# A change to a kernel

A Trainium2 kernel in Tile for eight cores. Each change is traced through the code before it is run; then its result is given, and at the end why.

## The inputs

From the reference program:

~~~python
kernel_name = 'mk_conv_preact_d2_conv_nchw256_8f5d54'
~~~

The reference program's inputs, by name, type and shape, before any split over the cores:

~~~text
x: bfloat16 [8, 256, 56, 56]
L0_conv_w1: bfloat16 [128, 256]
L0_conv_b1: bfloat16 [128]
L0_conv_w2: bfloat16 [3136, 128]
L0_conv_b2: bfloat16 [3136]
L1_conv_weight: bfloat16 [256, 256, 3, 3]
L1_conv_bias: bfloat16 [256]
L1_conv_ln_weight: bfloat16 [256]
L1_conv_ln_bias: bfloat16 [256]
~~~

## The kernel

This version passes the check below.

~~~python
import numpy as np
from concourse import mybir
import concourse.bass as bass
from concourse.libnrt import PhysicalAddress, get_dma_mask_from_physical, logical_to_physical_core_id
BF = mybir.dt.bfloat16
F16 = mybir.dt.float16
F32 = mybir.dt.float32
ALU = mybir.AluOpType
ACT = mybir.ActivationFunctionType
AX = mybir.AxisListType
PAIRS = [("H", ki, kj) for ki in range(7) for kj in (0, 2, 4)] + [("V", ki, 6) for ki in (0, 2, 4, 6)]
NPAIR = len(PAIRS)
Y0 = [0, 16, 32, 48, 56]
NCHUNK = 4
MAXR = 16
HR = 8
def input_shard_spec():
    ax = ("core_a", "core_b", "hbm")
    return {"x": (ax, None, None, None), "L1_conv_weight": (ax, None, None, None)}
def _consts():
    p = np.arange(128)
    ind1 = ((p[:, None] // 4) == ((p[None, :] % 64) // 2)).astype(np.float32) / 25088.0
    indx = ((p[:, None] // 4) == (p[None, :] // 4)).astype(np.float32) / 25088.0
    ind2 = (((p[:, None] % 64) // 2) == ((p[None, :] % 64) // 2)).astype(np.float32) / 25088.0
    ident = np.eye(128, dtype=np.float32)
    ones = np.ones((128, 128), np.float32)
    return np.concatenate([ind1, indx, ind2, ident, ones], axis=1)
def _constb():
    import ml_dtypes
    p = np.arange(128)
    ident = np.eye(128, dtype=np.float32)
    sel = ((p[:, None] % 64) == np.arange(64)[None, :]).astype(np.float32)
    return np.concatenate([ident, sel], axis=1).astype(ml_dtypes.bfloat16)
def _rows(kind, ki, c):
    kis = [ki] if kind == "H" or ki == 6 else [ki, ki + 1]
    lo = min(max(0, 3 - k) for k in kis)
    hi = max(min(56, 59 - k) for k in kis)
    return max(lo, Y0[c]) - Y0[c], min(hi, Y0[c + 1]) - Y0[c]
def _cols(kind, kj):
    if kind == "H":
        return (2, 56) if kj == 0 else (0, 56)
    return (0, 54)
ORDER = [10, 6, 7, 8, 9, 11, 12, 13, 14] + [0, 1, 2, 3, 4, 5] + [15, 16, 17, 18, 19, 20] + [21, 22, 23, 24]
R0 = 19
T_XN = [1000, 2700, 4400]
T_DELTA, T_TERN, T_COMB = 56000, 58000, 60000
T_MM = [None, 83000, 121000]
EXTRAS = sorted([(T_XN[0], 600), (T_XN[1], 600), (T_XN[2], 600), (T_DELTA, 350), (T_TERN, 800), (T_COMB, 1300),
                 (T_MM[1], 2000), (T_MM[2], 3100)])
def _plan():
    dve, pool = 0.0, 0.0
    todo = [[k for k in range(NPAIR)] for _ in range(NCHUNK)]
    ev = []
    ex = list(EXTRAS)
    def cost(c, k):
        kind, ki, kj = PAIRS[ORDER[k]]
        r0, r1 = _rows(kind, ki, c)
        c0, c1 = _cols(kind, kj) if k else (0, 56)
        return 4 * (r1 - r0) * (c1 - c0)
    c = 0
    while c < NCHUNK:
        if not todo[c]:
            c += 1
            continue
        while ex and dve >= ex[0][0]:
            dve += ex.pop(0)[1]
        left = sum(cost(c, k) for k in todo[c])
        if pool <= dve:
            cc, kk = c, None
            if todo[c][0] != 0:
                kk = todo[c][0]
                end = dve + (left - cost(c, kk)) / 1.92
                if pool + cost(c, kk) * 1.965 > end + 300:
                    kk = None
            if kk is None and c + 1 < NCHUNK and todo[c][0] != 0:
                cc = c + 1
                kk = todo[cc][1] if todo[cc][0] == 0 else todo[cc][0]
            if kk is not None:
                d = cost(cc, kk) * 1.965 + 30
                ev.append((pool, pool + d, "P", cc, kk, 0, 4))
                pool += d
                todo[cc].remove(kk)
                continue
            if c + 1 == NCHUNK:
                k = todo[c].pop(0)
                d = 75 + 0.75 * cost(c, k) / 1.92
                ev.append((dve, dve + d, "D", c, k, 0, 3))
                st = max(pool, dve)
                pool = st + 30 + 0.25 * cost(c, k) * 1.965
                ev.append((st + 1, pool, "P", c, k, 3, 4))
                dve += d
                continue
        k = todo[c].pop(0)
        d = 75 + cost(c, k) / 1.92
        ev.append((dve, dve + d, "D", c, k, 0, 4))
        dve += d
    return ev
def kernel(tc, ins, outs):
    nc = tc.nc
    out = outs[0]
    x = ins["x"][0].rearrange("c h w -> c (h w)")
    mult, add, sub, mx_, mn_ = ALU.mult, ALU.add, ALU.subtract, ALU.max, ALU.min
    ET = mybir.EngineType
    import contextlib
    stack = contextlib.ExitStack()
    with stack:
        keep = stack.enter_context(tc.sbuf_pool(name="keep", bufs=1))
        small = keep
        cst = keep.tile([128, 640], F32, name="cst")
        cstb = keep.tile([128, 192], BF, name="cstb")
        table = nc.inline_tensor(_consts())
        tableb = nc.inline_tensor(_constb())
        XS = keep.tile([128, 2, 3136], BF, name="XS", tag="xs_x1")
        gx = keep.tile([128, 1], F32, name="gx")
        gall = keep.tile([128, 8], F32, name="gall")
        ind1, indx, ind2 = cst[:, 0:128], cst[:, 128:256], cst[:, 256:384]
        identf, ones = cst[:, 384:512], cst[:, 512:640]
        ident, sel = cstb[:, 0:128], cstb[:, 128:192]
        l0 = contextlib.ExitStack()
        lp = l0.enter_context(tc.sbuf_pool(name="lp", bufs=1))
        psl = l0.enter_context(tc.psum_pool(name="psl", bufs=1))
        def wtile(dt=F32):
            n = 512 if dt == F32 else 1024
            return psl.tile([128, 2, n], dt, name="wps", tag="wps", bufs=2)
        w1n = lp.tile([128, 256], BF, name="w1n")
        w2n = keep.tile([128, 6272], BF, name="w2nt", tag="w2_wa")[0:64].rearrange("p (a b) -> p a b", a=49)
        b2t = lp.tile([128, 49], BF, name="b2t")
        b1t = lp.tile([128, 1], BF, name="b1t")
        b2f = lp.tile([128, 25], F32, name="b2f")
        b1f = lp.tile([128, 1], F32, name="b1f")
        xr = keep.tile([128, 6144], BF, name="xrt", tag="xr_w")[:, 0:4 * (R0 * 56 + 2)].rearrange("p (s q) -> p s q", s=4)
        H = lp.tile([128, 4, 62, 62], BF, name="H")
        V = lp.tile([128, 4, 62, 62], BF, name="V")
        XN = lp.tile([128, 2, 56, 62], BF, name="XN")
        w2T = lp.tile([128, NPAIR, 128], BF, name="w2T")
        w1T = lp.tile([128, 2, 128], BF, name="w1T")
        junk = lp.tile([128, 1792], BF, name="junk")
        sq1 = small.tile([128, 2, 16], F32, name="sq1")
        mxa = lp.tile([128, 2, 896], BF, name="mxa")
        mna = lp.tile([128, 2, 896], BF, name="mna")
        wloc = lp.tile([128, 2, 32, 9], BF, name="wloc")
        wgt = lp.tile([128, 2, 32, 9], BF, name="wgt")
        wlt = lp.tile([128, 2, 32, 9], BF, name="wlt")
        w02 = lp.tile([128, 2, 3, 32], BF, name="w02")
        wP = keep.tile([128, 2, 3, 4, 32], BF, name="wP")
        ga = keep.tile([128, 1], F32, name="ga")
        gaall = keep.tile([128, 8], F32, name="gaall")
        wabs = small.tile([128, 2], F32, name="wabs")
        lnw_b = small.tile([128, 3, 2], BF, name="lnw_b")
        lnw = small.tile([128, 3, 2], F32, name="lnw")
        xs_src = x.rearrange("(p t) q -> p (t q)", t=2)
        XSf = XS[:].rearrange("p t q -> p (t q)")
        w2g = ins["L0_conv_w2"].rearrange("(g p) r -> g p r", p=49)
        b2g = ins["L0_conv_b2"].rearrange("(g p) -> g p", p=49)
        xg = x.rearrange("(g s) q -> g s q", s=4)
        wv = ins["L1_conv_weight"].rearrange("o (g h s) a b -> h s g o (a b)", h=2, s=2)
        L = R0 * 56
        with tc.manual_schedule(engines={ET.SP, ET.Activation, ET.DVE, ET.Pool}):
            nc.scalar.preload_act_table_set("sqrt_and_others")
            for i in range(7):
                eng = nc.scalar if i in (1, 3) else nc.sync
                eng.dma_start(out=XSf[:, i * 896:(i + 1) * 896], in_=xs_src[:, i * 896:(i + 1) * 896])
                if i == 3:
                    nc.scalar.dma_start(out=cst[:, 0:256], in_=table[:, 0:256])
                    nc.scalar.dma_start(out=cstb[:, 0:192], in_=tableb[:, 0:192])
                    nc.scalar.dma_start(out=w1n[:], in_=ins["L0_conv_w1"][:, :])
            nc.sync.dma_start(out=w2n[:, 14:35], in_=w2g[:, 14:35])
            nc.sync.dma_start(out=xr[0:64, :, 1:1 + L], in_=xg[:, :, 0:L])
            nc.sync.dma_start(out=xr[64:128, :, 0:L], in_=xg[:, :, 0:L])
            nc.sync.dma_start(out=b1t[:], in_=ins["L0_conv_b1"].rearrange("(r o) -> r o", o=1))
            nc.sync.dma_start(out=b2t[0:64], in_=b2g)
            nc.sync.dma_start(out=b2t[64:128, 0:48], in_=b2g[:, 1:49])
            nc.sync.dma_start(out=w2n[:, 0:14], in_=w2g[:, 0:14])
            nc.sync.dma_start(out=w2n[:, 35:49], in_=w2g[:, 35:49])
            nc.sync.dma_start(out=cst[:, 256:640], in_=table[:, 256:640])
            nc.vector.memset(H[:, :, 0:3, :], 0.0)
            nc.vector.memset(H[:, :, 3:3 + R0, 0:3], 0.0)
            nc.vector.memset(H[:, :, 3:3 + R0, 58:62], 0.0)
            nc.vector.memset(H[:, :, 59:62, :], 0.0)
            nc.gpsimd.memset(XN[:, :, :, 0:3], 0.0)
            nc.gpsimd.memset(XN[:, :, :, 59:62], 0.0)
            nc.gpsimd.memset(w2T[:, 24, 64:128], 0.0)
            nc.gpsimd.memset(V[:, :, 0:2, :], 0.0)
            nc.gpsimd.memset(V[0:64, :, 2:3, :], 0.0)
            nc.gpsimd.memset(V[:, :, 59:62, :], 0.0)
            nc.gpsimd.memset(V[64:128, :, 58:59, :], 0.0)
            bst = lp.tile([128, 9, 6], F32, name="bst")
            ast = small.tile([128, 2, 3], F32, name="ast")
            for k, (a, n) in enumerate([(896, 896), (2688, 896), (4928, 448)]):
                seg = XSf[:, a:a + n]
                nc.scalar.activation(junk[:, 0:n], seg, ACT.Identity, accum_out=ast[:, 0, k:k + 1])
                nc.scalar.activation(junk[:, 0:n], seg, ACT.Square, accum_out=ast[:, 1, k:k + 1])
            dsegs = [0, 448, 1792, 2240, 3584, 4032, 4480, 5376, 5824]
            for k, a in enumerate(dsegs):
                nc.vector.bn_stats(bst[:, k, :], XSf[:, a:a + 448])
            mv = small.tile([128, 2], F32, name="mv")
            nc.vector.bn_aggr(mv[:], bst[:].rearrange("p a b -> p (a b)"))
            m2 = small.tile([128, 1], F32, name="m2")
            nc.vector.scalar_tensor_tensor(mv[:, 1:2], mv[:, 0:1], mv[:, 0:1], mv[:, 1:2], mult, add)
            asum = small.tile([128, 2], F32, name="asum")
            st = small.tile([128, 2], F32, name="st")
            nc.vector.tensor_reduce(asum[:], ast[:], AX.X, add)
            nc.vector.scalar_tensor_tensor(st[:], mv[:], 4032.0, asum[:], mult, add)
            tps = wtile(BF)
            for t in range(2):
                nc.tensor.transpose(tps[:, 0, t * 128:(t + 1) * 128], w1n[:, t::2], ident)
            nc.scalar.copy(w1T[:].rearrange("p s r -> p (s r)"), tps[:, 0, 0:256])
            def w2trans(ks):
                tp = wtile(BF)
                tpf = tp[:].rearrange("p a b -> p (a b)")
                for n, k in enumerate(ks):
                    kind, ki, kj = PAIRS[ORDER[k]]
                    for j in range(2):
                        if kind == "V" and ki == 6 and j:
                            continue
                        tap = 7 * ki + kj + j if kind == "H" else 7 * (ki + j) + 6
                        nc.tensor.transpose(tpf[:, n * 128 + j * 64:n * 128 + j * 64 + 64], w2n[:, tap, :], ident[0:64, 0:64])
                N = len(ks) * 128 - (64 if ks[-1] == 24 else 0)
                return tpf[:, 0:N], w2T[:].rearrange("p a b -> p (a b)")[:, ks[0] * 128:ks[0] * 128 + N]
            def tr(ks):
                ta, da = w2trans(ks)
                nc.scalar.copy(da, ta)
            tr(list(range(0, 4)))
            gps = wtile()
            nc.tensor.matmul(gps[:, 0, 0:2], ind1, st[:], start=True, stop=True)
            nc.tensor.matmul(gps[:, 0, 2:4], indx, st[:], start=True, stop=True)
            tr(list(range(4, 9)))
            g1 = small.tile([128, 2, 2], F32, name="g1")
            nc.vector.tensor_copy(g1[:].rearrange("p a b -> p (a b)"), gps[:, 0, 0:4])
            mean1 = g1[:, 0, 0:1]
            var1 = small.tile([128, 2], F32, name="var1")
            nc.vector.tensor_mul(var1[:], g1[:, :, 0], g1[:, :, 0])
            nc.vector.tensor_sub(var1[:], g1[:, :, 1], var1[:])
            nc.vector.tensor_scalar(var1[:], var1[:], 0.0, 1e-5, mx_, add)
            std1 = small.tile([128, 2], F32, name="std1")
            nc.scalar.activation(std1[:], var1[:], ACT.Sqrt)
            rstd1 = small.tile([128, 2], F32, name="rstd1")
            nc.vector.reciprocal(rstd1[:], std1[:])
            nmr1 = small.tile([128, 2], F32, name="nmr1")
            nc.vector.scalar_tensor_tensor(nmr1[:], g1[:, :, 0], -1.0, rstd1[:], mult, mult)
            rp, np_ = rstd1[:, 0:1], nmr1[:, 0:1]
            rx, nx = rstd1[:, 1:2], nmr1[:, 1:2]
            def xn_rows(eng, a, b):
                o = XN[:, :, a:b, 3:59]
                i = XS[:, :, a * 56:b * 56].rearrange("p t (r w) -> p t r w", w=56)
                if eng == "v":
                    nc.vector.tensor_scalar(o, i, rx, nx, mult, add)
                else:
                    nc.scalar.activation(o, i, ACT.Identity, bias=nx, scale=rx)
            NH = [(Y0[c + 1] - Y0[c]) // HR for c in range(NCHUNK)]
            def h_mm(c):
                hps = wtile()
                for hf in range(NH[c]):
                    for t in range(2):
                        for q in range(2):
                            r = Y0[c] + HR * hf
                            nc.tensor.matmul(hps[64 * q:64 * q + 64, hf, 0:448].rearrange("p (r w) -> p r w", w=56), w1T[:, t, 64 * q:64 * q + 64],
                                             XN[:, t, r:r + HR, 3:59], start=(t == 0), stop=(t == 1), skip_group_check=True)
                return hps
            xn_rows("v", 0, 8)
            xn_rows("v", 8, 16)
            src = xr[:, :, 1:1 + L].rearrange("p s (r w) -> p s r w", w=56)
            for s in range(3):
                nc.vector.tensor_scalar(H[:, s, 3:3 + R0, 3:58], src[:, s, :, 0:55], rp, np_, mult, add)
            nc.scalar.activation(H[:, 3, 3:3 + R0, 3:58], src[:, 3, :, 0:55], ACT.Identity, bias=np_, scale=rp)
            src2 = xr[:, :, 0:L].rearrange("p s (r w) -> p s r w", w=56)
            nc.gpsimd.tensor_scalar(H[0:64, :, 3:3 + R0, 58], src[0:64, :, :, 55], rp[0:64], np_[0:64], mult, add)
            nc.gpsimd.tensor_scalar(H[64:128, :, 3:3 + R0, 2], src2[64:128, :, :, 0], rp[64:128], np_[64:128], mult, add)
            nc.gpsimd.tensor_copy(b1f[:], b1t[:])
            nc.gpsimd.tensor_copy(b2f[:, 0:21].rearrange("p (a b) -> p a b", b=3), b2t[:].rearrange("p (a b) -> p a b", b=7)[:, :, 0:6:2])
            nc.gpsimd.tensor_copy(b2f[0:64, 21:25], b2t[0:64, 6:49:14])
            nc.gpsimd.tensor_copy(b2f[64:128, 21:24], b2t[64:128, 12:41:14])
            nc.gpsimd.memset(b2f[64:128, 24:25], 0.0)
            nc.gpsimd.tensor_add(b2f[64:128, 10:11], b2f[64:128, 10:11], std1[64:128, 0:1])
            h_pool = l0.enter_context(tc.sbuf_pool(name="h1", bufs=2))
            def h_ev(c, hps, first=False):
                h1 = h_pool.tile([128, 2, 448], BF, name="h1")
                for hf in range(NH[c]):
                    if first and hf:
                        nc.vector.tensor_scalar(h1[:, hf], hps[:, hf, 0:448], b1f[:], None, add)
                    else:
                        nc.scalar.activation(h1[:, hf], hps[:, hf, 0:448], ACT.Identity, bias=b1f[:])
                return h1
            x1 = keep.tile([128, 2, 3136], BF, name="x1", tag="xs_x1")
            wt_pool = l0.enter_context(tc.sbuf_pool(name="wt", bufs=8))
            pr_pool = l0.enter_context(tc.sbuf_pool(name="pr", bufs=5))
            pg_pool = l0.enter_context(tc.sbuf_pool(name="pg", bufs=2))
            wg_pool = l0.enter_context(tc.sbuf_pool(name="wg", bufs=2))
            plan = _plan()
            wAll = keep.tile([128, 6272], BF, name="wAllt", tag="w2_wa")[:, 0:6144].rearrange("p (r f) -> p r f", r=8)
            wW = keep.tile([128, 6144], BF, name="wWt", tag="xr_w")[:].rearrange("p (o i x j c) -> p o i x j c", o=2, i=2, x=3, j=4)
            h1s = {0: h_ev(0, h_mm(0), True)}
            state = {}
            accs = {}
            def geom(c, k):
                kind, ki, kj = PAIRS[ORDER[k]]
                r0, r1 = _rows(kind, ki, c)
                c0, c1 = _cols(kind, kj)
                return kind, ki, kj, r0, r1, c0, c1
            def halves(r0, r1):
                for hf in range(2):
                    a, b = max(r0, HR * hf), min(r1, HR * hf + HR)
                    if a < b:
                        yield hf, a, b
            def do_wt(e):
                c, k = e[3], e[4]
                kind, ki, kj, r0, r1, c0, c1 = geom(c, k)
                h1 = h1s[c]
                wps = wtile()
                for hf, a, b in halves(r0, r1):
                    for q in range(2):
                        nc.tensor.matmul(wps[64 * q:64 * q + 64, hf, (a - HR * hf) * 56:(b - HR * hf) * 56], w2T[:, k, 64 * q:64 * q + 64],
                                         h1[:, hf, (a - HR * hf) * 56:(b - HR * hf) * 56], start=True, stop=True, skip_group_check=True)
                wt = (wg_pool if e[2] == "P" else wt_pool).tile([128, MAXR, 56], BF, name="wt" + e[2])
                bias = b2f[:, ORDER[k]:ORDER[k] + 1]
                if c == 0 and k == 0:
                    nc.scalar.activation(wt[:, 0:8, :].rearrange("p r w -> p (r w)"), wps[:, 0, 0:448], ACT.Identity, bias=bias)
                    nc.vector.tensor_scalar(wt[:, 8:16, :].rearrange("p r w -> p (r w)"), wps[:, 1, 0:448], bias, None, add)
                elif r0 == 0 and r1 == 16:
                    nc.scalar.activation(wt[:].rearrange("p (a r) w -> p a (r w)", a=2), wps[:, :, 0:448], ACT.Identity, bias=bias)
                else:
                    for hf, a, b in halves(r0, r1):
                        nc.scalar.activation(wt[:, a:b, :].rearrange("p r w -> p (r w)"), wps[:, hf, (a - HR * hf) * 56:(b - HR * hf) * 56], ACT.Identity, bias=bias)
                state[c, k] = wt
            def do_prod(e):
                c, k = e[3], e[4]
                kind, ki, kj, r0, r1, c0, c1 = geom(c, k)
                if k == 0:
                    c0, c1 = 0, 56
                wt = state[c, k]
                on_pool = e[2] == "P"
                s0, s1 = e[5], e[6]
                if s0 == 0:
                    P = (pg_pool if on_pool else pr_pool).tile([128, 4, MAXR, 56], BF, name="pr" + e[2])
                    state[c, k, "p"] = P
                P = state[c, k, "p"]
                plane = H if kind == "H" else V
                y0 = Y0[c]
                eng = nc.gpsimd if on_pool else nc.vector
                eng.tensor_mul(P[:, s0:s1, r0:r1, c0:c1],
                               wt[:, r0:r1, c0:c1][:, None, :, :].broadcast_to([128, s1 - s0, r1 - r0, c1 - c0]),
                               plane[:, s0:s1, y0 + ki + r0:y0 + ki + r1, kj + c0:kj + c1])
            def do_acc(e):
                c, k = e[3], e[4]
                kind, ki, kj, r0, r1, c0, c1 = geom(c, k)
                if k == 0:
                    c0, c1 = 0, 56
                    accs[c] = [[psl.tile([128, 512], F32, name=f"acc{sp}{hf}") for hf in range(NH[c])] for sp in range(2)]
                P = state.pop((c, k, "p"))
                for hf, a, b in halves(r0, r1):
                    for sp in range(2):
                        for h in range(2):
                            dst = accs[c][sp][hf][h * 64:(h + 1) * 64, 0:448].rearrange("p (r w) -> p r w", w=56)
                            nc.tensor.matmul(dst[:, a - HR * hf:b - HR * hf, c0:c1], sel, P[:, 2 * h + sp, a:b, c0:c1],
                                             start=(k == 0), stop=False, skip_group_check=True)
            def xs_(c, a=0, b=None):
                return x1[:, :, Y0[c] * 56:Y0[c + 1] * 56]
            def do_evac(c):
                for hf in range(2):
                    for sp in range(2):
                        o = x1[:, sp, Y0[c] * 56 + hf * 448:Y0[c] * 56 + hf * 448 + 448]
                        nc.scalar.activation(o, accs[c][sp][hf][:, 0:448], ACT.Identity, accum_out=sq1[:, 0, c * 4 + hf * 2 + sp:c * 4 + hf * 2 + sp + 1])
            def do_sq(c):
                nc.scalar.activation(junk[:].rearrange("p (s q) -> p s q", s=2), xs_(c), ACT.Square, accum_out=sq1[:, 1, c:c + 1])
            def halve(T, op, w):
                nc.vector.tensor_tensor(T[:, :, 0:w], T[:, :, 0:w], T[:, :, w:2 * w], op)
            def do_mm(c):
                prev = xs_(0) if c == 1 else None
                for T_, op in ((mxa, mx_), (mna, mn_)):
                    nc.vector.tensor_tensor(T_[:], prev if c == 1 else T_[:], xs_(c), op)
                    if c == 2:
                        halve(T_, op, 448)
            def fill(a, b, part):
                for sh in range(2):
                    s_ = slice(2 * sh, 2 * sh + 2)
                    xf_ = XN[sh::2].rearrange("p t r w -> p t (r w)")[:, :, a * 62:b * 62]
                    def dst(T, lo, off):
                        return T[lo:lo + 64, s_].rearrange("p t r w -> p t (r w)")[:, :, (a + 3) * 62 - off:(b + 3) * 62 - off]
                    if "H" in part:
                        nc.sync.dma_start(out=dst(H, 0, 0), in_=xf_)
                        nc.sync.dma_start(out=dst(H, 64, 1), in_=xf_)
                    if "V" in part:
                        nc.sync.dma_start(out=dst(V, 0, 0), in_=xf_)
                        nc.sync.dma_start(out=dst(V, 64, 62), in_=xf_)
            def prep_w():
                for s in range(2):
                    for h in range(2):
                        nc.sync.dma_start(out=wloc[h * 64:(h + 1) * 64, s], in_=wv[h, s])
                for j, nm in enumerate(("L1_conv_ln_weight", "L1_conv_ln_bias", "L1_conv_bias")):
                    v = ins[nm].rearrange("(g h s) -> h g s", h=2, s=2)
                    for h in range(2):
                        nc.sync.dma_start(out=lnw_b[h * 64:(h + 1) * 64, j, :], in_=v[h])
            dl = small.tile([128, 2], F32, name="dl")
            def gather(dst, src, pattern):
                with tc.collective(replica_groups=[list(range(8))], shared_outs=[dst], sems=1) as cc:
                    inc = cc.remote_dma_broadcast_einops(dst, src, remote_sem=cc.sems[0], repeat=pattern)
                    cc.wait_inc(cc.sems[0], inc, acquire=[dst])
            def wsum():
                nc.scalar.activation(junk[:, 0:576], wloc[:].rearrange("p s o t -> p (s o t)"), ACT.Abs, accum_out=wabs[:, 0:1])
            def wtot():
                dps = wtile()
                nc.tensor.matmul(dps[:, 0, 0:1], ones, wabs[:, 0:1], start=True, stop=True)
                nc.scalar.copy(ga[:], dps[:, 0, 0:1])
            def wdelta():
                nc.vector.tensor_reduce(dl[:, 1:2], gaall[:], AX.X, add)
                nc.vector.tensor_scalar(dl[:, 0:1], dl[:, 1:2], -0.7 / 589824.0, None, mult)
                nc.vector.tensor_scalar(dl[:, 1:2], dl[:, 1:2], 0.7 / 589824.0, None, mult)
                nc.vector.tensor_copy(lnw[:], lnw_b[:])
            def wtern():
                nc.vector.tensor_scalar(wgt[:], wloc[:], dl[:, 1:2], None, ALU.is_gt)
                nc.vector.tensor_scalar(wlt[:], wloc[:], dl[:, 0:1], None, ALU.is_lt)
                nc.vector.tensor_sub(wgt[:], wgt[:], wlt[:])
            def wcomb():
                q = wgt[:].rearrange("p s o (a b) -> p s b a o", b=3)
                a = [q[:, :, :, j, :] for j in range(3)]
                nc.vector.tensor_add(w02[:], a[0], a[2])
                nc.vector.tensor_add(wP[:, :, :, 1, :], w02[:], a[1])
                nc.vector.tensor_sub(wP[:, :, :, 2, :], w02[:], a[1])
                nc.vector.tensor_add(wP[:, :, :, 0, :], a[0], a[0])
                nc.vector.tensor_add(wP[:, :, :, 3, :], a[2], a[2])
            def wlay(s, h):
                src = wAll.rearrange("p r (a g h s) -> p h s a r g", a=24, g=8, h=2, s=2)[:, h, s]
                dst = wW.rearrange("p o i x j (h r g) -> p o h (i x j) r g", h=2, r=8)[:, s, h]
                nc.scalar.copy(dst, src)
            evs = []
            n = [0]
            def at(t, f, *a):
                n[0] += 1
                evs.append((t, n[0], f, a))
            cend = {}
            cbeg = {}
            for e in plan:
                s0, f0, w, c, k, sa, sb = e
                cend[c] = max(cend.get(c, 0), f0)
                cbeg[c] = min(cbeg.get(c, 1e9), s0)
            for e in plan:
                s0, f0, w, c, k, sa, sb = e
                if sa == 0:
                    at(s0 - (8000 if w == "P" and s0 > 9000 else 4800), do_wt, e)
                    f1 = max(g[1] for g in plan if g[3:5] == e[3:5] or (g[3] == c and g[4] == 0))
                    f1 += 0 if k == 0 else 1
                    at(max(f1, (cend[c - 1] + 130) if c else 0) + 100, do_acc, e)
                at(s0, do_prod, e)
            for c in range(NCHUNK):
                if c < 3:
                    at(cend[c] + 120, do_evac, c)
                    at(cend[c] + 6000, do_sq, c)
                    if c:
                        at(T_MM[c], do_mm, c)
                if c:
                    def hh(c=c):
                        h1s[c] = h_ev(c, h_mm(c))
                    at(cbeg[c] - 9000, hh)
            for i, (a, b) in enumerate([(16, 30), (30, 43), (43, 56)]):
                at(T_XN[i], xn_rows, "v", a, b)
            at(T_XN[0] + 1900, fill, 0, 30, "V")
            at(T_XN[1] + 1900, fill, R0, 43, "H")
            at(T_XN[2] + 1900, fill, 43, 56, "H")
            at(T_XN[2] + 1950, fill, 30, 56, "V")
            at(15000, prep_w)
            at(40000, wsum)
            at(41500, wtot)
            at(44000, gather, gaall[:], ga[:], "R p f -> S p (R f)")
            at(T_DELTA, wdelta)
            at(T_TERN, wtern)
            at(T_COMB, wcomb)
            at(T_COMB + 5000, gather, wAll, wP[:].rearrange("p s b j o -> p (s b j o)"), "R p f -> S p R f")
            for i in range(4):
                at(84000 + 7000 * i, wlay, i // 2, i % 2)
            at(-1500, tr, list(range(9, 17)))
            at(800, tr, list(range(17, 25)))
            evs.sort(key=lambda z: (z[0], z[1]))
            for _, _, f, a in evs:
                f(*a)
            nmean = small.tile([128, 1], F32, name="nmean")
            mm = small.tile([128, 6], F32, name="mm")
            m4 = mm[:, 0:4].rearrange("p (a s) -> p a s", s=2)
            nc.vector.memset(mm[:, 4:6], 1e-6)
            eps5 = small.tile([128, 1], F32, name="eps5")
            nc.vector.memset(eps5[:], 1e-5)
            x3 = xs_(3)
            for i in range(2):
                nc.scalar.activation(junk[:, 0:448], accs[3][i][0][:, 0:448], ACT.Square, accum_out=sq1[:, 1, 3 + i:4 + i])
                nc.vector.tensor_scalar(x3[:, 1 - i], accs[3][1 - i][0][:, 0:448], 1.0, 0.0, mult, add, accum_out=sq1[:, 0, 12 + i:13 + i])
            S = small.tile([128, 2], F32, name="S")
            nc.vector.tensor_reduce(S[:, 0:1], sq1[:, 0, 0:14], AX.X, add)
            nc.vector.tensor_reduce(S[:, 1:2], sq1[:, 1, 0:5], AX.X, add)
            spt = wtile()
            nc.tensor.matmul(spt[:, 0, 0:2], ind2, S[:], start=True, stop=True)
            nc.vector.tensor_tensor(mxa[:, :, 0:448], mxa[:, :, 0:448], x3, mx_)
            g2 = small.tile([128, 2], F32, name="g2")
            nc.vector.tensor_copy(g2[:], spt[:, 0, 0:2])
            nv = small.tile([128, 1], F32, name="nv")
            nr = small.tile([128, 1], F32, name="nr")
            vn = small.tile([128, 1], F32, name="vn")
            r1_ = small.tile([128, 1], F32, name="r1_")
            sd2 = small.tile([128, 1], F32, name="sd2")
            a1 = small.tile([128, 2], F32, name="a1")
            a_c = small.tile([128, 2], F32, name="a_c")
            b_c = small.tile([128, 2], F32, name="b_c")
            nc.vector.scalar_tensor_tensor(nv[:], g2[:, 0:1], g2[:, 0:1], g2[:, 1:2], mult, sub)
            nc.vector.tensor_scalar(nr[:], nv[:], 0.0, 1e-5, mn_, sub)
            nc.vector.reciprocal(nr[:], nr[:])
            nc.vector.scalar_tensor_tensor(vn[:], nv[:], 0.0, nr[:], mn_, mult)
            spu = wtile()
            nc.tensor.matmul(spu[:, 0, 0:1], ones, vn[:], start=True, stop=True)
            nc.scalar.activation(r1_[:], nr[:], ACT.Sqrt, scale=-1.0)
            nc.scalar.activation(sd2[:], spu[:, 0, 0:1], ACT.Sqrt, bias=eps5[:], scale=1.0 / 128.0)
            nc.vector.tensor_scalar(nmean[:], g2[:, 0:1], -1.0, None, mult)
            nc.vector.tensor_tensor(mna[:, :, 0:448], mna[:, :, 0:448], x3, mn_)
            nc.vector.tensor_scalar(a1[:], lnw[:, 0, :], r1_[:], None, mult)
            nc.vector.reciprocal(sd2[:], sd2[:])
            halve(mxa, mx_, 224)
            halve(mna, mn_, 224)
            nc.vector.tensor_scalar(a_c[:], a1[:], sd2[:], None, mult)
            halve(mxa, mx_, 112)
            halve(mna, mn_, 112)
            nc.vector.scalar_tensor_tensor(b_c[:], a_c[:], nmean[:], lnw[:, 1, :], mult, add)
            nc.vector.tensor_reduce(m4[:, 0, :], mxa[:, :, 0:112], AX.X, mx_)
            nc.vector.tensor_reduce(m4[:, 1, :], mna[:, :, 0:112], AX.X, mn_)
            nc.vector.tensor_tensor(m4, m4, a_c[:, None, :].broadcast_to([128, 2, 2]), mult)
            nc.vector.tensor_tensor(m4, m4, b_c[:, None, :].broadcast_to([128, 2, 2]), add)
            cand = small.tile([128, 1], F32, name="cand")
            nc.vector.tensor_reduce(cand[:], mm[:, 0:5], AX.X, mx_, apply_absolute_value=True)
            spv = wtile()
            nc.tensor.matmul(spv[:, 0, 0:128], cand[:].broadcast_to([128, 128]), identf, start=True, stop=True)
            nc.vector.tensor_reduce(gx[:], spv[:, 0, 0:128], AX.X, mx_)
            gather(gall[:], gx[:], "R p f -> S p (R f)")
            gam = small.tile([128, 1], F32, name="gam")
            qi = small.tile([128, 1], F32, name="qi")
            A = small.tile([128, 2], F32, name="A")
            B = small.tile([128, 2], F32, name="B")
            bo = small.tile([128, 2], F32, name="bo")
            nc.vector.tensor_scalar(bo[:], lnw[:, 2, :], mean1, None, add)
            nc.vector.tensor_scalar(a1[:], a_c[:], 128.0, None, mult)
            nc.vector.tensor_scalar(b_c[:], b_c[:], 128.0, None, mult)
            nc.vector.tensor_reduce(gam[:], gall[:], AX.X, mx_)
            nc.vector.reciprocal(qi[:], gam[:])
            nc.vector.tensor_scalar(A[:], a1[:], qi[:], None, mult)
            nc.vector.tensor_scalar(B[:], b_c[:], qi[:], 1536.0, mult, add)
        l0.close()
        cp = stack.enter_context(tc.sbuf_pool(name="cp", bufs=1, reuse_waits="tile"))
        xq = cp.tile([128, 2, 58, 58], F16, name="xq")
        T = [cp.tile([128, 2, 28, 58], F16, name=f"T{j}") for j in range(4)]
        xf = cp.tile([128, 2, 3136], BF, name="xf")
        PB = [0, 3, 7, 11, 15, 19, 22, 25, 28]
        NCH = len(PB) - 1
        ch = [cp.tile([128, 2, (PB[k + 1] - PB[k]) * 112], BF, name=f"ch{k}") for k in range(NCH)]
        land = [[cp.tile([128, 7, (PB[k + 1] - PB[k]) * 112], BF, name=f"land{k}{so}") for so in range(2)] for k in range(NCH)]
        nc.gpsimd.memset(xq[:, :, 0:1, :], 1536.0)
        nc.gpsimd.memset(xq[:, :, 57:58, :], 1536.0)
        nc.gpsimd.memset(xq[:, :, 1:57, 0:1], 1536.0)
        nc.gpsimd.memset(xq[:, :, 1:57, 57:58], 1536.0)
        psc = stack.enter_context(tc.psum_pool(name="psc", bufs=4, reuse_waits="tile"))
        ep = stack.enter_context(tc.sbuf_pool(name="ep", bufs=3, reuse_waits="tile"))
        edges = [0] + [min(56, 2 * PB[k + 1] + 1) for k in range(NCH)]
        def quant(k):
            a, b = edges[k], edges[k + 1]
            for s in range(2):
                o = xq[:, s, 1 + a:1 + b, 1:57]
                i = x1[:, s, a * 56:b * 56].rearrange("p (r w) -> p r w", w=56)
                if k == 0 and s == 0:
                    nc.vector.tensor_scalar(o, i, A[:, s:s + 1], B[:, s:s + 1], mult, add)
                else:
                    nc.scalar.activation(o, i, ACT.Identity, bias=B[:, s:s + 1], scale=A[:, s:s + 1])
                if k == 0:
                    nc.vector.tensor_scalar(o, o, 1408.0, 1664.0, mx_, mn_)
            if k:
                q = xq[:, :, 1 + a:1 + b, 1:57]
                nc.vector.tensor_scalar(q, q, 1408.0, 1664.0, mx_, mn_)
        def trans(k):
            pa, pb = PB[k], PB[k + 1]
            d = [xq[:, :, 2 * pa + j:2 * pb + j - 1:2, :] for j in range(4)]
            o = [T[j][:, :, pa:pb, :] for j in range(4)]
            for s in range(2):
                nc.vector.scalar_tensor_tensor(o[1][:, s], d[1][:, s], -3072.0, d[2][:, s], add, add)
            nc.vector.tensor_tensor(o[2], d[2], d[1], sub)
            nc.vector.tensor_tensor(o[0], d[0], d[2], sub)
            nc.vector.tensor_tensor(o[3], d[3], d[1], sub)
        def fin(k):
            a, b = 2 * PB[k] * 56, 2 * PB[k + 1] * 56
            for s in range(2):
                nc.scalar.activation(xf[:, s, a:b], x1[:, s, a:b], ACT.Identity, bias=bo[:, s:s + 1])
        def conv(k):
            pa, pb = PB[k], PB[k + 1]
            n = (pb - pa) * 56
            for so in range(2):
                bank = [psc.tile([128, 512], F32, name=f"y{u}") for u in range(2)]
                ev = [ep.tile([128, 2, 224], F16, name=f"ev{u}") for u in range(2)]
                uv = ep.tile([128, 4, 2, 56], F16, name="uv")
                for u, js in enumerate(((1, 2), (0, 3))):
                    for r, j in enumerate(js):
                        m = 0
                        for si in range(2):
                            for dx in range(3):
                                nc.tensor.matmul(bank[u][:, r * 224:r * 224 + n], wW[:, so, si, dx, j, :], T[j][:, si, pa:pb, dx:dx + 56],
                                                 start=(m == 0), stop=(m == 5), skip_group_check=True)
                                m += 1
                    nc.scalar.activation(ev[u][:, :, 0:n], bank[u][:, 0:448].rearrange("p (r c) -> p r c", r=2)[:, :, 0:n], ACT.Identity, scale=0.01 / 256.0)
                    if u == 0:
                        e4 = [ev[0][:, q, 0:n].rearrange("p (r w) -> p r w", w=56) for q in range(2)]
                        nc.vector.tensor_tensor(uv[:, 0:pb - pa, 0, :], e4[0], e4[1], add)
                        nc.vector.tensor_tensor(uv[:, 0:pb - pa, 1, :], e4[0], e4[1], sub)
                nc.vector.tensor_tensor(uv[:, 0:pb - pa], uv[:, 0:pb - pa], ev[1][:, :, 0:n].rearrange("p e (r w) -> p r e w", w=56), add)
                nc.vector.scalar_tensor_tensor(ch[k][:, so, :], uv[:, 0:pb - pa].rearrange("p r e w -> p (r e w)"), gam[:], xf[:, so, 2 * pa * 56:2 * pb * 56], mult, add)
        with tc.manual_schedule(engines={ET.Activation, ET.PE, ET.DVE}):
            quant(0)
            trans(0)
            quant(1)
            trans(1)
            fin(0)
            for k in range(NCH):
                if k + 2 < NCH:
                    quant(k + 2)
                    trans(k + 2)
                if k + 1 < NCH:
                    fin(k + 1)
                conv(k)
        ov = out.rearrange("b (g h s) y x -> b h g s (y x)", h=2, s=2)
        with tc.collective(replica_groups=[list(range(8))], shared_outs=[l[:] for pr in land for l in pr], sems=2 * NCH) as cc:
            for arm in tc.SwitchCoreId([ET.Pool, ET.SP], n=128):
                rank = arm.logical % 8
                base = arm.logical - rank
                if rank != 0:
                    dst = PhysicalAddress.from_phys(logical_to_physical_core_id(base, arm.node_id_4), node_id=arm.node_id_4)
                    mask = get_dma_mask_from_physical(arm.pa.phys, dst.phys)
                    for k in range(NCH):
                        for so in range(2):
                            cc.remote_dma(land[k][so][:, rank - 1], ch[k][:, so], remote_sem=cc.sems[2 * k + so], pid=dst.pnc, routing_id=dst.rid, dma_engine_mask=mask)
                else:
                    cc.wait_entry_barrier(synchronizes=[])
                    tot = 0
                    for r in range(1, 8):
                        src = PhysicalAddress.from_phys(logical_to_physical_core_id(base + r, arm.node_id_4), node_id=arm.node_id_4)
                        tot += bin(get_dma_mask_from_physical(src.phys, arm.pa.phys)).count('1')
                    for k in range(NCH):
                        a, b = 2 * PB[k] * 56, 2 * PB[k + 1] * 56
                        for so in range(2):
                            for h in range(2):
                                nc.sync.dma_start(out=ov[0, h, :, so, a:b], in_=ch[k][h * 64:(h + 1) * 64, so])
                            cc.wait_inc(cc.sems[2 * k + so], tot, acquire=[land[k][so][:]])
                            for h in range(2):
                                nc.sync.dma_start(out=ov[1:8, h, :, so, a:b].rearrange("r g q -> g r q"), in_=land[k][so][h * 64:(h + 1) * 64])
~~~

## The check

Each version is built for the chip and then run in the instruction-level simulator with its race detector on. The run must end, and the outputs must be finite and agree with the reference within bounds. A version can fail by a data race, a semaphore race, a deadlock, NaN or inf, wrong values, a read of memory that it has not written, or a refusal by the build. The simulator fills memory that was never written with NaN and refuses most reads of bytes that still belong to an earlier tile. Tile gives a tile its slot at its first write; tiles of one tag take their slots in the order in which the code first writes them, while other ready work may be reordered; a deadlock over slots is found when the kernel is built.

## Change 1, to the kernel above

~~~diff
--- before.py
+++ after.py
@@ -42,10 +42,10 @@
     return (0, 54)
 ORDER = [10, 6, 7, 8, 9, 11, 12, 13, 14] + [0, 1, 2, 3, 4, 5] + [15, 16, 17, 18, 19, 20] + [21, 22, 23, 24]
 R0 = 19
-T_XN = [1000, 2700, 4400]
+T_XN = [6000, 15000, 26000]
 T_DELTA, T_TERN, T_COMB = 56000, 58000, 60000
 T_MM = [None, 83000, 121000]
-EXTRAS = sorted([(T_XN[0], 600), (T_XN[1], 600), (T_XN[2], 600), (T_DELTA, 350), (T_TERN, 800), (T_COMB, 1300),
+EXTRAS = sorted([(T_XN[0], 600), (T_DELTA, 350), (T_TERN, 800), (T_COMB, 1300),
                  (T_MM[1], 2000), (T_MM[2], 3100)])
 def _plan():
     dve, pool = 0.0, 0.0
@@ -201,6 +201,11 @@
             st = small.tile([128, 2], F32, name="st")
             nc.vector.tensor_reduce(asum[:], ast[:], AX.X, add)
             nc.vector.scalar_tensor_tensor(st[:], mv[:], 4032.0, asum[:], mult, add)
+            def warm(n):
+                wp = psl.tile([128, 512], F32, name="acc11")
+                for _ in range(n):
+                    nc.tensor.matmul(wp[0:124, 0:448], H[:, 0, 0:2, :].rearrange("p r w -> p (r w)"), H[:, :, 0:2, 0:56], start=True, stop=True, skip_group_check=True)
+            warm(16)
             tps = wtile(BF)
             for t in range(2):
                 nc.tensor.transpose(tps[:, 0, t * 128:(t + 1) * 128], w1n[:, t::2], ident)
@@ -220,11 +225,13 @@
             def tr(ks):
                 ta, da = w2trans(ks)
                 nc.scalar.copy(da, ta)
+            warm(4)
             tr(list(range(0, 4)))
             gps = wtile()
             nc.tensor.matmul(gps[:, 0, 0:2], ind1, st[:], start=True, stop=True)
             nc.tensor.matmul(gps[:, 0, 2:4], indx, st[:], start=True, stop=True)
-            tr(list(range(4, 9)))
+            ta_, da_ = w2trans(list(range(4, 9)))
+            warm(8)
             g1 = small.tile([128, 2, 2], F32, name="g1")
             nc.vector.tensor_copy(g1[:].rearrange("p a b -> p (a b)"), gps[:, 0, 0:4])
             mean1 = g1[:, 0, 0:1]
@@ -234,6 +241,7 @@
             nc.vector.tensor_scalar(var1[:], var1[:], 0.0, 1e-5, mx_, add)
             std1 = small.tile([128, 2], F32, name="std1")
             nc.scalar.activation(std1[:], var1[:], ACT.Sqrt)
+            nc.scalar.copy(da_, ta_)
             rstd1 = small.tile([128, 2], F32, name="rstd1")
             nc.vector.reciprocal(rstd1[:], std1[:])
             nmr1 = small.tile([128, 2], F32, name="nmr1")
@@ -249,12 +257,16 @@
                     nc.scalar.activation(o, i, ACT.Identity, bias=nx, scale=rx)
             NH = [(Y0[c + 1] - Y0[c]) // HR for c in range(NCHUNK)]
             def h_mm(c):
-                hps = wtile()
+                if c == 0:
+                    hps = [psl.tile([128, 512], F32, name=f"acc0{hf}") for hf in range(2)]
+                else:
+                    tl = wtile()
+                    hps = [tl[:, hf, :] for hf in range(2)]
                 for hf in range(NH[c]):
                     for t in range(2):
                         for q in range(2):
                             r = Y0[c] + HR * hf
-                            nc.tensor.matmul(hps[64 * q:64 * q + 64, hf, 0:448].rearrange("p (r w) -> p r w", w=56), w1T[:, t, 64 * q:64 * q + 64],
+                            nc.tensor.matmul(hps[hf][64 * q:64 * q + 64, 0:448].rearrange("p (r w) -> p r w", w=56), w1T[:, t, 64 * q:64 * q + 64],
                                              XN[:, t, r:r + HR, 3:59], start=(t == 0), stop=(t == 1), skip_group_check=True)
                 return hps
             xn_rows("v", 0, 8)
@@ -273,13 +285,10 @@
             nc.gpsimd.memset(b2f[64:128, 24:25], 0.0)
             nc.gpsimd.tensor_add(b2f[64:128, 10:11], b2f[64:128, 10:11], std1[64:128, 0:1])
             h_pool = l0.enter_context(tc.sbuf_pool(name="h1", bufs=2))
-            def h_ev(c, hps, first=False):
+            def h_ev(c, hps):
                 h1 = h_pool.tile([128, 2, 448], BF, name="h1")
                 for hf in range(NH[c]):
-                    if first and hf:
-                        nc.vector.tensor_scalar(h1[:, hf], hps[:, hf, 0:448], b1f[:], None, add)
-                    else:
-                        nc.scalar.activation(h1[:, hf], hps[:, hf, 0:448], ACT.Identity, bias=b1f[:])
+                    nc.scalar.activation(h1[:, hf], hps[hf][:, 0:448], ACT.Identity, bias=b1f[:])
                 return h1
             x1 = keep.tile([128, 2, 3136], BF, name="x1", tag="xs_x1")
             wt_pool = l0.enter_context(tc.sbuf_pool(name="wt", bufs=8))
@@ -289,7 +298,7 @@
             plan = _plan()
             wAll = keep.tile([128, 6272], BF, name="wAllt", tag="w2_wa")[:, 0:6144].rearrange("p (r f) -> p r f", r=8)
             wW = keep.tile([128, 6144], BF, name="wWt", tag="xr_w")[:].rearrange("p (o i x j c) -> p o i x j c", o=2, i=2, x=3, j=4)
-            h1s = {0: h_ev(0, h_mm(0), True)}
+            h1s = {0: h_ev(0, h_mm(0))}
             state = {}
             accs = {}
             def geom(c, k):
@@ -306,21 +315,25 @@
                 c, k = e[3], e[4]
                 kind, ki, kj, r0, r1, c0, c1 = geom(c, k)
                 h1 = h1s[c]
-                wps = wtile()
+                if c == 0 and k == 0:
+                    wps = [psl.tile([128, 512], F32, name=f"acc1{hf}") for hf in range(2)]
+                else:
+                    wtl = wtile()
+                    wps = [wtl[:, hf, :] for hf in range(2)]
                 for hf, a, b in halves(r0, r1):
                     for q in range(2):
-                        nc.tensor.matmul(wps[64 * q:64 * q + 64, hf, (a - HR * hf) * 56:(b - HR * hf) * 56], w2T[:, k, 64 * q:64 * q + 64],
+                        nc.tensor.matmul(wps[hf][64 * q:64 * q + 64, (a - HR * hf) * 56:(b - HR * hf) * 56], w2T[:, k, 64 * q:64 * q + 64],
                                          h1[:, hf, (a - HR * hf) * 56:(b - HR * hf) * 56], start=True, stop=True, skip_group_check=True)
                 wt = (wg_pool if e[2] == "P" else wt_pool).tile([128, MAXR, 56], BF, name="wt" + e[2])
                 bias = b2f[:, ORDER[k]:ORDER[k] + 1]
                 if c == 0 and k == 0:
-                    nc.scalar.activation(wt[:, 0:8, :].rearrange("p r w -> p (r w)"), wps[:, 0, 0:448], ACT.Identity, bias=bias)
-                    nc.vector.tensor_scalar(wt[:, 8:16, :].rearrange("p r w -> p (r w)"), wps[:, 1, 0:448], bias, None, add)
+                    nc.scalar.activation(wt[:, 0:8, :].rearrange("p r w -> p (r w)"), wps[0][:, 0:448], ACT.Identity, bias=bias)
+                    nc.vector.tensor_scalar(wt[:, 8:16, :].rearrange("p r w -> p (r w)"), wps[1][:, 0:448], bias, None, add)
                 elif r0 == 0 and r1 == 16:
-                    nc.scalar.activation(wt[:].rearrange("p (a r) w -> p a (r w)", a=2), wps[:, :, 0:448], ACT.Identity, bias=bias)
+                    nc.scalar.activation(wt[:].rearrange("p (a r) w -> p a (r w)", a=2), wtl[:, :, 0:448], ACT.Identity, bias=bias)
                 else:
                     for hf, a, b in halves(r0, r1):
-                        nc.scalar.activation(wt[:, a:b, :].rearrange("p r w -> p (r w)"), wps[:, hf, (a - HR * hf) * 56:(b - HR * hf) * 56], ACT.Identity, bias=bias)
+                        nc.scalar.activation(wt[:, a:b, :].rearrange("p r w -> p (r w)"), wps[hf][:, (a - HR * hf) * 56:(b - HR * hf) * 56], ACT.Identity, bias=bias)
                 state[c, k] = wt
             def do_prod(e):
                 c, k = e[3], e[4]
@@ -337,9 +350,10 @@
                 plane = H if kind == "H" else V
                 y0 = Y0[c]
                 eng = nc.gpsimd if on_pool else nc.vector
-                eng.tensor_mul(P[:, s0:s1, r0:r1, c0:c1],
-                               wt[:, r0:r1, c0:c1][:, None, :, :].broadcast_to([128, s1 - s0, r1 - r0, c1 - c0]),
-                               plane[:, s0:s1, y0 + ki + r0:y0 + ki + r1, kj + c0:kj + c1])
+                for a, b in ([(0, 8), (8, 16)] if c == 0 and k == 0 else [(r0, r1)]):
+                    eng.tensor_mul(P[:, s0:s1, a:b, c0:c1],
+                                   wt[:, a:b, c0:c1][:, None, :, :].broadcast_to([128, s1 - s0, b - a, c1 - c0]),
+                                   plane[:, s0:s1, y0 + ki + a:y0 + ki + b, kj + c0:kj + c1])
             def do_acc(e):
                 c, k = e[3], e[4]
                 kind, ki, kj, r0, r1, c0, c1 = geom(c, k)
@@ -436,7 +450,7 @@
             for e in plan:
                 s0, f0, w, c, k, sa, sb = e
                 if sa == 0:
-                    at(s0 - (8000 if w == "P" and s0 > 9000 else 4800), do_wt, e)
+                    at(s0 - (9500 if w == "P" and s0 > 9000 else 6500), do_wt, e)
                     f1 = max(g[1] for g in plan if g[3:5] == e[3:5] or (g[3] == c and g[4] == 0))
                     f1 += 0 if k == 0 else 1
                     at(max(f1, (cend[c - 1] + 130) if c else 0) + 100, do_acc, e)
@@ -450,13 +464,15 @@
                 if c:
                     def hh(c=c):
                         h1s[c] = h_ev(c, h_mm(c))
-                    at(cbeg[c] - 9000, hh)
-            for i, (a, b) in enumerate([(16, 30), (30, 43), (43, 56)]):
-                at(T_XN[i], xn_rows, "v", a, b)
-            at(T_XN[0] + 1900, fill, 0, 30, "V")
-            at(T_XN[1] + 1900, fill, R0, 43, "H")
-            at(T_XN[2] + 1900, fill, 43, 56, "H")
-            at(T_XN[2] + 1950, fill, 30, 56, "V")
+                    at(cbeg[c] - 12000, hh)
+            at(T_XN[0], xn_rows, "v", 16, 30)
+            at(T_XN[0] + 1000, fill, 0, 30, "V")
+            at(T_XN[0] + 1000, fill, R0, 30, "H")
+            for i, (a, b) in ((1, (30, 43)), (2, (43, 56))):
+                m = (a + b) // 2
+                at(T_XN[i], xn_rows, "a", a, m)
+                at(T_XN[i] + 1500, xn_rows, "a", m, b)
+                at(T_XN[i] + 2500, fill, a, b, "HV")
             at(15000, prep_w)
             at(40000, wsum)
             at(41500, wtot)
@@ -467,8 +483,8 @@
             at(T_COMB + 5000, gather, wAll, wP[:].rearrange("p s b j o -> p (s b j o)"), "R p f -> S p R f")
             for i in range(4):
                 at(84000 + 7000 * i, wlay, i // 2, i % 2)
-            at(-1500, tr, list(range(9, 17)))
-            at(800, tr, list(range(17, 25)))
+            at(3000, tr, list(range(9, 17)))
+            at(9500, tr, list(range(17, 25)))
             evs.sort(key=lambda z: (z[0], z[1]))
             for _, _, f, a in evs:
                 f(*a)
@@ -526,6 +542,7 @@
             nc.tensor.matmul(spv[:, 0, 0:128], cand[:].broadcast_to([128, 128]), identf, start=True, stop=True)
             nc.vector.tensor_reduce(gx[:], spv[:, 0, 0:128], AX.X, mx_)
             gather(gall[:], gx[:], "R p f -> S p (R f)")
+            warm(10)
             gam = small.tile([128, 1], F32, name="gam")
             qi = small.tile([128, 1], F32, name="qi")
             A = small.tile([128, 2], F32, name="A")
~~~

### Trace

1. The diff in order.
- `T_XN` becomes 6000, 15000, 26000, and `EXTRAS` loses two 600 ns entries, so `_plan()` gives other times.
- `warm(n)` adds matmuls from H rows 0:2 into tag `acc11`; it is called with 16, 4, 8 and 10.
- The copy of the w2T block 4..8 moves after the Sqrt.
- `h_mm(0)` uses tags `acc00`, `acc01`; `do_wt` for (0,0) uses `acc10`, `acc11`; `h_ev` stays on ScalarE.
- The first product is split into rows 0:8 and 8:16.
- `do_wt` leads grow to 9500 (Pool) and 6500 (DVE); `hh` moves to 12000 ahead.
- Rows 30..56 of XN move to ScalarE, and the fills and two `tr` calls are re-timed.

2. Does `warm` read written bytes within legal shapes? `nc.vector.memset(H[:, :, 0:3, :], 0.0)` covers rows 0:2 on every plane, and H fills start at row 21 or later. The stationary operand has 2*62 = 124 columns, the moving one 4*2*56 = 448, and the output is 448 fp32 = 1792 bytes, inside a 2 KiB bank. H lives until `l0.close()`. This is sound.

3. Do the borrowed PSUM tags fit? `wps` takes 2 slots of 2 banks and the four acc tags take one bank each: 8 banks, as the Trainium skill's PSUM page gives. The borrowed tiles' last readers all come before `do_acc` of (0,0). `h_mm` and `do_wt` of chunk 0 start and stop their own groups. No conflict follows.

4. Are w2T blocks written before `do_wt` reads them? The new plan runs as follows: D k0 0–1942; P k1 0–6397; D k2, k3, k4 to 7467; the extra moves DVE to 8067; P k5 6397–13469; D k6, k7, k8 to 13825; P k9 at 13469. Its `do_wt` is at 3969, after `tr` 9..16 at 3000. The moved copy of blocks 4..8 precedes all events. k17 starts on DVE at 24183, so its `do_wt` is at 17683, after 9500. Closed.

5. Do XN, the planes and the XS/x1 slot still hold? Chunk 0 ends at 37283, and `do_evac(0)` at 37403 comes after the last XS read at 27500. The first chunk-1 event is Pool k1 at 32030, so `hh(1)` is at 20030, after rows 30..43 (15000, 16500). Fills at 7000, 17500 and 28500 precede their product readers: V is first used near 30008. These close.

6. Can the longer Pool lead trap ScalarE? `wg_pool` and `pg_pool` have 2 slots each, and ScalarE and Pool are in `manual_schedule`, so their queues follow the event order. The plan near the end of chunk 2 decides it. Continuing by hand:
- Chunk 1: P k2 38851–45924, k7 to 52996, k12 to 59817, k16 to 66890, k20 to 73962; DVE ends at 76025. Pool prefetches chunk 2's k1, 73962–80783.
- Chunk 2: P k4 80783–87604, k7 to 94677, k12 to 101498, k17 to 108571. DVE stands at 108825 with k21..k24 left.

7. Does Pool take k21 there? The test is `pool + cost(c, kk) * 1.965 > end + 300`. Here `end` = 108825 + 10368/1.92 = 114225, plus 300 gives 114525; the left side is 108571 + 3456*1.965 = 115362. It is too late by about 840 ns, so Pool prefetches chunk 3: a = (3,1), 108571–111996. DVE then reaches 112575 and Pool again cannot take k23 (118787 against 114675), so b = (3,2) runs 111996–115547. DVE ends chunk 2 at 116325. `do_evac(2)` is therefore at 116445.

8. Was this boundary the same before the edit? With the three old extras, DVE stands at 110025 at this decision, so the limit is 115725 and 115362 fits. Pool takes k21, and no chunk-3 product is prefetched. The retimed extras change the structure here.

9. The next whole Pool products in chunk 3. k0 is split (its product tile is a `prD`, its weights a `wtD`): DVE to 117100, Pool to 117235. D k3 goes to 118108. Then c' = (3,4) on Pool 117235–120661. D k5, k6, k7 go to 120871; d = (3,8) 120661–123772. D k9 goes to 121846, the extra at 121000 makes 124946, and Pool takes e = (3,10) at 123772. The `wtP` tiles in order are a, b, c', d, e.

10. Which slots do they wait for? `do_wt(e)` is at 123772 − 9500 = 114272. With 2 slots, e's `wtP` takes the one of c', so its ScalarE write waits for Pool's `do_prod(c')`. The `prP` tile of c' takes the slot of a, which is read by `do_acc(a)`. That matmul accumulates into `accs[3]`, after k0 has first written `acc00` and `acc10`. Each such tag has one slot, held by `accs[2]` until `do_evac(2)` reads it on ScalarE.

11. Is `do_evac(2)` ahead of `do_wt(e)` on ScalarE? The event times are 114272 for `do_wt(e)` and 116445 for the evacuation, more than 2 µs apart. ScalarE is in `manual_schedule`, so its queue follows the event order and the evacuation stays behind. The ring is: ScalarE `do_wt(e)` → Pool `do_prod(c')` → PE `do_acc(a)` → ScalarE `do_evac(2)`, behind `do_wt(e)`. No freedom of PE order breaks it, because the PE link is a data and slot dependency.

12. Could a smaller neighbour avoid it? `do_wt(d)` at 111161 needs only `do_prod(b)`, whose `prP` slot comes from chunk 2's k17, accumulated without any evacuation; that one proceeds. The ring begins with e.

13. The remaining places: the final `warm(10)` follows the chunk-2 use of `acc11` and is ordered by its slot; the split product covers all 16 rows; `ta_` keeps its `wps` slot until the copy. None fails on its own. The slot ring does not depend on timing in the run, so the forecast is a deadlock found when the kernel is built.

Verdict before the run: it deadlocks (chance of passing: 6 in 100).

### Result

The version deadlocked.

~~~text
concourse.bass_interp.DeadlockException: Deadlock detected!
Tile acc11_2102 (needed by I-2103, InstMatmult from kernel.py::207) is waiting for a slot of tag 'acc11' (without tag= or offset=, a tile's tag is its name) of pool 'psl' (bufs=1); all of that tag's slots are held by acc11_1366.
Tile wtP_1792 (needed by I-1793, InstActivation from kernel.py::336) is waiting for a slot of tag 'wtP' (without tag= or offset=, a tile's tag is its name) of pool 'wg' (bufs=2); all of that tag's slots are held by wtP_1708, wtP_1760.
Tile prP_1826 (needed by I-1827, InstTensorTensor from kernel.py::354) is waiting for a slot of tag 'prP' (without tag= or offset=, a tile's tag is its name) of pool 'pg' (bufs=2); all of that tag's slots are held by prP_1717, prP_1767.
Tile wps_1842 (needed by I-1843, InstMatmult from kernel.py::325) is waiting for a slot of tag 'wps' (without tag= or offset=, a tile's tag is its name) of pool 'psl' (bufs=2); all of that tag's slots are held by wps_1789, wps_1794.
Tile acc00_1828 (needed by I-1830, InstMatmult from kernel.py::368) is waiting for a slot of tag 'acc00' (without tag= or offset=, a tile's tag is its name) of pool 'psl' (bufs=1); all of that tag's slots are held by acc00_1363.
Tile acc10_1829 (needed by I-1832, InstMatmult from kernel.py::368) is waiting for a slot of tag 'acc10' (without tag= or offset=, a tile's tag is its name) of pool 'psl' (bufs=1); all of that tag's slots are held by acc10_1365.
If the tiles on a line above must be live at the same time, raise bufs= for their tag or give some of them another tag.
Core 0, ins I-1798, InstActivation from kernel.py::336 deadlocked waiting for instruction I-1793, InstActivation from kernel.py::336 to start in instruction I-1798
Core 0, ins I-1820, InstActivation from kernel.py::376 deadlocked waiting for instruction I-1798, InstActivation from kernel.py::336 to start in instruction I-1820
[cut]
~~~

## Trying a fix

Step 11 found this ring: `wtP_1792` is the tile of e, `prP_1826` that of c', `acc00_1828` and `acc10_1829` are `accs[3]`, and I-1820 is likely the evacuation queued behind I-1793. The fourth-next `do_wt` must follow `do_evac`; the clamp needs no space.

~~~diff
--- before.py
+++ after.py
@@ -451,5 +451,9 @@
                 s0, f0, w, c, k, sa, sb = e
                 if sa == 0:
-                    at(s0 - (9500 if w == "P" and s0 > 9000 else 6500), do_wt, e)
+                    tw = s0 - (9500 if w == "P" and s0 > 9000 else 6500)
+                    g4 = [g for g in plan if g[2] == "P" and g[5] == 0 and g[0] < s0][-4:-3]
+                    if w == "P" and c and g4 and g4[0][3] == c:
+                        tw = max(tw, cend[c - 1] + 125)
+                    at(tw, do_wt, e)
                     f1 = max(g[1] for g in plan if g[3:5] == e[3:5] or (g[3] == c and g[4] == 0))
                     f1 += 0 if k == 0 else 1
~~~

Four Pool products before e stands a, in chunk 3, so `do_wt(e)` moves from 114272 to 116450, behind `do_evac(2)` at 116445 and ahead of its product at 123772. The evacuation then frees `acc00`, `acc10` and `acc11`. Earlier boundaries prefetch one Pool product and already satisfy the rule. No tile or byte is added. The remaining risk is a fault after this point, such as in the closing `warm(10)`, that the deadlock hid. Chance of passing: 85 in 100.

The patched version passed the check.

The patched version passed: with `do_wt(e)` at 116450, behind `do_evac(2)` at 116445, the build found no deadlock, and no second fault appeared. It was not run on a chip. The patch cures the fault. By the plan's arithmetic it moves e alone, since the next Pool weight write would stand at 117823, and it cuts e's lead from 9500 to 7322 while every other lead and slot count stays. The guard covers Pool products alone.

## Why change 1 failed

The deciding rule is that an engine inside `manual_schedule` keeps the order of the event list, so a write placed before an evacuation may not wait, directly or through other engines, for a slot that this evacuation frees. It comes from the `tc.manual_schedule` line; the ring closes through the two slots each of `wg_pool` and `pg_pool` and the single slot of each acc tag. Before the change Pool took (2,21) at the deciding point, so nothing of chunk 3 was prefetched.

On a chip. The build stops while the instructions are being ordered, so no program exists and nothing reaches a chip.

The trace in hindsight. The forecast was right, and by the reported cause. Steps 9 to 11 decided it. Recounting gives the same 108825, 115362, 114272 and 116445, and step 8's 110025 for the older plan also holds.

Step 1 is false in "`h_ev` stays on ScalarE": the removed branch `if first and hf:` ran chunk 0's second half on `nc.vector`, and the change moves it to ScalarE. Nothing later rests on it. The longer Pool lead was not needed for the ring: with 8000 the write would stand at 115772, still before the evacuation (not run). The patched version keeps the 9500 lead for the other late Pool products and the new plan as well, which fits the placement of e as the fault.

To carry over. When a change alters the time estimates of a static plan that fixes engine order, replan every chunk boundary by hand and check, for each prefetched product and the products that reuse its slots, whether a slot wait of any instruction, directly or through other engines, depends on an evacuation placed later on that instruction's own engine.
